# A change to a kernel

A Trainium2 kernel in Tile for eight cores. Each change is traced through the code before it is run; then its result is given, and at the end why.

## The reference

~~~python
import numpy as np
import jax
import jax.numpy as jnp
def _softmax(x, axis=-1):
    return jax.nn.softmax(x, axis=axis)
def _gelu(x):
    return jax.nn.gelu(x, approximate=True)
def _silu(x):
    return jax.nn.silu(x)
def _sigmoid(x):
    return jax.nn.sigmoid(x)
def _layernorm(x, axis=-1, eps=1e-05):
    m = jnp.mean(x, axis=axis, keepdims=True)
    v = jnp.var(x, axis=axis, keepdims=True)
    return (x - m) / jnp.sqrt(v + eps)
def _scatter_add(tgt, idx, src, axis=0):
    return tgt.at[idx].add(src)
def _segment_sum(src, seg, n):
    return jax.ops.segment_sum(src, seg, n)
kernel_name = 'mk_seq_postln_d1_jaxref_r4_360aa1'
def setup_float32(seed: int=0):
    np.random.seed(seed)
    _w = jnp.asarray
    def _L0_attn_setup():
        import math
        import jax, jax.numpy as jnp
        import numpy as np
        EPS_SUM = 1e-07
        EPS_NORM = 1e-12
        def _l2norm(x, axis):
            n = jnp.sqrt(jnp.sum(x * x, axis=axis, keepdims=True))
            return x / jnp.maximum(n, EPS_NORM)
        key = jax.random.key(0)
        ks = jax.random.split(key, 5)
        b, N, C = (4, 1024, 256)
        x = jax.random.normal(ks[0], (b, N, C), dtype=jnp.float32)
        Wqkv = jax.random.normal(ks[1], (C, 3 * C), dtype=jnp.float32) / math.sqrt(C)
        bqkv = jax.random.normal(ks[2], (3 * C,), dtype=jnp.float32) * 0.01
        Wln = jax.random.normal(ks[3], (C, C), dtype=jnp.float32) / math.sqrt(C)
        bln = jax.random.normal(ks[4], (C,), dtype=jnp.float32) * 0.01
        return {'x': x, 'Wqkv': Wqkv, 'bqkv': bqkv, 'Wln': Wln, 'bln': bln}
    _L0_attn_in = _L0_attn_setup()
    def _L0_ffn_setup():
        import jax, jax.numpy as jnp
        import numpy as np
        B, S, D = (4, 1024, 256)
        E, H = (16, 128)
        key = jax.random.key(0)
        k0, k1, k2, k3 = jax.random.split(key, 4)
        std = 1.0 / np.sqrt(D)
        input_tensor = jax.random.normal(k0, (B, S, D), dtype=jnp.float32)
        expert_sel = jax.random.normal(k1, (E, D), dtype=jnp.float32) * std
        keys = jax.random.normal(k2, (E, D, H), dtype=jnp.float32) * std
        values = jax.random.normal(k3, (E, H, D), dtype=jnp.float32) * (1.0 / np.sqrt(E * H))
        return {'input_tensor': input_tensor, 'expert_sel': expert_sel, 'keys': keys, 'values': values}
    _L0_ffn_in = _L0_ffn_setup()
    _d = {'L0_attn_x': _L0_attn_in['x'], 'L0_attn_Wqkv': _L0_attn_in['Wqkv'], 'L0_attn_bqkv': _L0_attn_in['bqkv'], 'L0_attn_Wln': _L0_attn_in['Wln'], 'L0_attn_bln': _L0_attn_in['bln'], 'L0_ffn_expert_sel': _L0_ffn_in['expert_sel'], 'L0_ffn_keys': _L0_ffn_in['keys'], 'L0_ffn_values': _L0_ffn_in['values']}
    _x0 = _d['L0_attn_x']
    _d['L0_attn_x'] = jax.random.normal(jax.random.fold_in(jax.random.key(0), 1), (8, 1024, 256), dtype=_x0.dtype)
    del _x0
    return _d
def reference_float32(L0_attn_x, L0_attn_Wqkv, L0_attn_bqkv, L0_attn_Wln, L0_attn_bln, L0_ffn_expert_sel, L0_ffn_keys, L0_ffn_values):
    def _L0_attn_ref(x, Wqkv, bqkv, Wln, bln):
        import math
        import jax, jax.numpy as jnp
        import numpy as np
        EPS_SUM = 1e-07
        EPS_NORM = 1e-12
        def _l2norm(x, axis):
            n = jnp.sqrt(jnp.sum(x * x, axis=axis, keepdims=True))
            return x / jnp.maximum(n, EPS_NORM)
        b, N, C = x.shape
        qkv = x @ Wqkv + bqkv
        q, k, v = jnp.split(qkv, 3, axis=2)
        q = q - q.mean(axis=2, keepdims=True)
        k = k - k.mean(axis=2, keepdims=True)
        q2 = q * q
        k2 = k * k
        q2 = q2 / (q2.sum(axis=2, keepdims=True) + EPS_SUM)
        q2 = _l2norm(q2, axis=-1)
        k2 = k2 / (k2.sum(axis=2, keepdims=True) + EPS_SUM)
        k2 = _l2norm(k2, axis=-2)
        kv = jnp.einsum('bnc,bnd->bcd', k2, v)
        t2 = jnp.einsum('bnc,bcd->bnd', q2, kv) / math.sqrt(N)
        return (v + t2) @ Wln + bln
    def _L0_ffn_ref(input_tensor, expert_sel, keys, values):
        import jax, jax.numpy as jnp
        import numpy as np
        B, S, D = (4, 1024, 256)
        E, H = (16, 128)
        sel = jax.nn.sigmoid(jnp.einsum('bsd,ed->bse', input_tensor, expert_sel))
        scores = jax.nn.relu(jnp.einsum('bsd,edh->bseh', input_tensor, keys))
        out = jnp.einsum('bseh,ehv,bse->bsv', scores, values, sel)
        return out
    x = L0_attn_x
    x = _layernorm(x + _L0_attn_ref(x, L0_attn_Wqkv, L0_attn_bqkv, L0_attn_Wln, L0_attn_bln), axis=-1)
    x = _layernorm(x + _L0_ffn_ref(x, L0_ffn_expert_sel, L0_ffn_keys, L0_ffn_values), axis=-1)
    return x
_drawn_inputs = setup_float32
def setup_float32(seed=0):
    import zlib
    import numpy as np
    out = dict(_drawn_inputs(seed))
    spreads = {}
    factors = {'L0_attn_bln': 8.0}
    for name, (base, spread) in spreads.items():
        noise = np.random.default_rng([zlib.crc32(name.encode()), seed]).standard_normal(out[name].shape)
        drawn = base * np.exp(spread * noise) if base else spread * noise
        out[name] = jnp.asarray(drawn.astype(out[name].dtype))
    for name, factor in factors.items():
        out[name] = (out[name] * factor).astype(out[name].dtype)
    return out
def setup_inputs():
    return {k: jnp.asarray(v).astype(jnp.bfloat16) for k, v in setup_float32(0).items()}
def reference(**inputs):
    out = reference_float32(**{k: v.astype(jnp.float32) for k, v in inputs.items()})
    return jax.tree.map(lambda v: v.astype(jnp.bfloat16), out)
~~~

## The kernel

This version passes the check below.

~~~python
import concourse.bass as bass
import concourse.tile as tile
from concourse import mybir
from concourse.libnrt import PhysicalAddress, logical_to_physical_core_id
from concourse.replica_groups import get_dma_mask_from_physical
P = 128
N = 1024
C = 256
T = N // P
E = 16
G = 4
PIECES = ((0, 2), (2, 2), (4, 1), (5, 1), (6, 1), (7, 1))
BF = mybir.dt.bfloat16
FP = mybir.dt.float32
ACT = mybir.ActivationFunctionType
ALU = mybir.AluOpType
def input_shard_spec():
    return {"L0_attn_x": (("core_a", "core_b", "hbm"), None, None)}
def _phys(arm, rank):
    base = arm.logical - arm.logical % 8
    return logical_to_physical_core_id(base + rank, arm.node_id_4, trn_type="TRN2")
def kernel(tc, ins, outs):
    nc = tc.nc
    x = ins["L0_attn_x"]
    wqkv = ins["L0_attn_Wqkv"]
    bqkv = ins["L0_attn_bqkv"]
    wln = ins["L0_attn_Wln"]
    bln = ins["L0_attn_bln"]
    esel = ins["L0_ffn_expert_sel"]
    keys = ins["L0_ffn_keys"]
    values = ins["L0_ffn_values"]
    out = outs[0]
    with (
        tc.sbuf_pool(name="cst", bufs=1) as cst,
        tc.sbuf_pool(name="wk", bufs=8) as wk,
        tc.psum_pool(name="pb", bufs=4) as pb,
        tc.tile_pool(name="dr", bufs=1, space=bass.MemoryType.DRAM) as dr,
    ):
        o_sb = [cst.tile([P, n, C], BF, name=f"o{p}") for p, (_, n) in enumerate(PIECES)]
        recv = [cst.tile([P, 7, n * C], BF, name=f"recv{p}") for p, (_, n) in enumerate(PIECES)]
        with tc.manual_schedule():
            _compute(tc, ins, cst, wk, pb, dr, o_sb)
        ov = out[:, :, :].rearrange("r (p t) c -> p r t c", t=T)
        with tc.collective(replica_groups=[list(range(8))], shared_outs=[r[:] for r in recv],
                           sems=len(PIECES)) as cc:
            for arm in tc.SwitchCoreId([mybir.EngineType.Pool, mybir.EngineType.SP]):
                rank = arm.logical % 8
                if rank == 0:
                    me = arm.pa.phys
                    inc = sum(bin(get_dma_mask_from_physical(_phys(arm, r), me)).count("1") for r in range(1, 8))
                    cc.wait_entry_barrier(synchronizes=[r[:] for r in recv])
                    for p, (t0, n) in enumerate(PIECES):
                        nc.sync.dma_start(out=ov[:, 0, t0:t0 + n, :], in_=o_sb[p][:])
                        cc.wait_inc(cc.sems[p], inc, acquire=[recv[p][:]])
                        nc.sync.dma_start(out=ov[:, 1:8, t0:t0 + n, :].rearrange("p r t c -> p r (t c)"),
                                          in_=recv[p][:])
                else:
                    dst = _phys(arm, 0)
                    pa = PhysicalAddress.from_phys(dst, node_id=arm.node_id_4)
                    mask = get_dma_mask_from_physical(arm.pa.phys, dst)
                    for p in range(len(PIECES)):
                        cc.remote_dma(recv[p][:, rank - 1, :], o_sb[p][:].rearrange("p t c -> p (t c)"),
                                      remote_sem=cc.sems[p], pid=pa.pnc, routing_id=pa.rid,
                                      dma_engine_mask=mask)
def _compute(tc, ins, cst, wk, pb, dr, o_sb):
    nc = tc.nc
    x, wqkv, bqkv = ins["L0_attn_x"], ins["L0_attn_Wqkv"], ins["L0_attn_bqkv"]
    wln, bln = ins["L0_attn_Wln"], ins["L0_attn_bln"]
    esel, keys, values = ins["L0_ffn_expert_sel"], ins["L0_ffn_keys"], ins["L0_ffn_values"]
    x_sb = [cst.tile([P, 2, C], BF, name=f"x_sb{g}") for g in range(G)]
    wq_sb = cst.tile([P, 2, C], BF, name="wq_sb")
    wk_sb = cst.tile([P, 2, C], BF, name="wk_sb")
    wv_sb = cst.tile([P, 2, C], BF, name="wv_sb")
    wln_sb = cst.tile([P, 2, C], BF, name="wln_sb")
    brow = cst.tile([P, 512], BF, name="brow")
    browc = cst.tile([P, 512], BF, name="browc")
    bvcol = cst.tile([P, 2], BF, name="bvcol")
    blnb = cst.tile([P, C], BF, name="blnb")
    es_sb = cst.tile([P, C], BF, name="es_sb")
    keys_sb = [cst.tile([P, 4, 2, P], BF, name=f"keys_sb{j}") for j in range(4)]
    val_sb = [cst.tile([P, 4, C], BF, name=f"val_sb{j}") for j in range(4)]
    ident = cst.tile([P, P], BF, name="ident")
    row0 = cst.tile([P, P], BF, name="row0")
    ones = cst.tile([P, 1], BF, name="ones")
    eps5 = cst.tile([P, 1], FP, name="eps5")
    mhalf = cst.tile([P, 2], FP, name="mhalf")
    selp = [cst.tile([P, P], BF, name=f"selp{g}") for g in range(G)]
    dum = cst.tile([P, 2], FP, name="dum")
    warm = cst.tile([P, 512], BF, name="warm")
    nc.gpsimd.memset(ident[:], 0.0)
    nc.gpsimd.affine_select(out=ident[:], in_=ident[:], compare_op=ALU.not_equal, fill=1.0,
                            base=0, pattern=[[-1, P]], channel_multiplier=1)
    nc.vector.memset(warm[:], 0.0)
    nc.vector.memset(eps5[:], 1e-5)
    nc.vector.memset(es_sb[:], 0.0)
    nc.vector.memset(browc[:], 0.0)
    nc.vector.memset(row0[:], 0.0)
    nc.vector.memset(row0[0:1, :], 1.0)
    nc.vector.memset(ones[:], 1.0)
    nc.vector.memset(mhalf[:], -0.5)
    xd = x[0].rearrange("(p t) c -> p t c", t=T)
    wd = wqkv[:, :].rearrange("(p k) n -> p k n", k=2)
    kd = keys[:, :, :].rearrange("e (p k) h -> p e k h", k=2)
    vd = values[:, :, :].rearrange("e h d -> h e d")
    nc.sync.dma_start(out=wk_sb[:], in_=wd[:, :, C:2 * C])
    nc.sync.dma_start(out=x_sb[0][:], in_=xd[:, 0:2, :])
    nc.sync.dma_start(out=brow[0:1, :], in_=bqkv[0:512].rearrange("(o n) -> o n", o=1))
    nc.sync.dma_start(out=x_sb[1][:], in_=xd[:, 2:4, :])
    nc.sync.dma_start(out=wv_sb[:], in_=wd[:, :, 2 * C:3 * C])
    nc.sync.dma_start(out=wln_sb[:], in_=wln[:, :].rearrange("(p k) n -> p k n", k=2))
    nc.sync.dma_start(out=x_sb[2][:], in_=xd[:, 4:6, :])
    nc.sync.dma_start(out=x_sb[3][:], in_=xd[:, 6:8, :])
    nc.sync.dma_start(out=wq_sb[:], in_=wd[:, :, 0:C])
    nc.sync.dma_start(out=es_sb[0:E, :], in_=esel[:, :])
    for j in range(4):
        nc.sync.dma_start(out=keys_sb[j][:], in_=kd[:, 4 * j:4 * j + 4])
    for j in range(4):
        nc.sync.dma_start(out=val_sb[j][:], in_=vd[:, 4 * j:4 * j + 4])
    nc.gpsimd.dma_start(out=bvcol[:], in_=bqkv[512:768].rearrange("(p k) -> p k", k=2))
    nc.gpsimd.dma_start(out=blnb[:], in_=bln[:].rearrange("(o n) -> o n", o=1).to_broadcast([P, C]))
    for g in range(G):
        nc.gpsimd.memset(selp[g][:], 0.0)
    nc.scalar.activation(out=dum[:, 0:1], in_=eps5[:], func=ACT.Sqrt)
    def warmup(n):
        ps = pb.tile([P, 512], FP, name="psw0", tag="acc0", bufs=1)
        for i in range(n):
            nc.tensor.matmul(ps[:], warm[:, 0:P], warm[:], start=True, stop=True)
    junk = cst.tile([P, C], BF, name="junk")
    def wsum(src, name):
        sm = cst.tile([P, 2], FP, name=f"{name}_sum")
        for k in range(2):
            nc.scalar.activation(out=junk[:], in_=src[:, k, :], func=ACT.Identity, accum_out=sm[:, k:k + 1])
        return sm
    def wcenter(dst, src, sm):
        for k in range(2):
            nc.vector.tensor_scalar(out=dst[:, k, :], in0=src[:, k, :], scalar1=sm[:, k:k + 1], scalar2=None,
                                    op0=ALU.subtract)
    def tomean(sm):
        nc.vector.tensor_scalar(out=sm[:], in0=sm[:], scalar1=1.0 / C, scalar2=None, op0=ALU.mult)
    def bsum(g):
        sm = cst.tile([1, 1], FP, name=f"brow_sum{g}")
        nc.vector.reduce_sum(out=sm[:], in_=brow[0:1, g * C:(g + 1) * C], axis=mybir.AxisListType.X)
        return sm
    def bcenter(g, sm):
        sl = slice(g * C, (g + 1) * C)
        nc.vector.tensor_scalar(out=browc[0:1, sl], in0=brow[0:1, sl], scalar1=sm[:], scalar2=None,
                                op0=ALU.subtract)
    wkc = cst.tile([P, 2, C], BF, name="wkc")
    wqc = cst.tile([P, 2, C], BF, name="wqc")
    xT = [cst.tile([P, 2, 512], BF, name=f"xT{h}") for h in range(2)]
    def xtrans(g):
        ps = pb.tile([P, 2, 2 * P], BF, name="psT", tag="tr", bufs=2)
        for i in range(2):
            for k in range(2):
                nc.tensor.transpose(ps[:, k, i * P:(i + 1) * P], x_sb[g][:, i, k::2], ident[:])
        return ps
    def xevac(g, ps, eng):
        dst = xT[g // 2][:, :, (g % 2) * 2 * P:(g % 2 + 1) * 2 * P]
        if eng is nc.scalar:
            nc.scalar.copy(out=dst, in_=ps[:])
        else:
            nc.vector.tensor_copy(out=dst, in_=ps[:])
    def xt(t, k):
        return xT[t // 4][:, k, (t % 4) * P:(t % 4 + 1) * P]
    k2n = cst.tile([P, T, C], BF, name="k2n")
    k4n = cst.tile([P, T, C], BF, name="k4n")
    vb = cst.tile([P, T, C], BF, name="vb")
    xb = cst.tile([P, T, C], FP, name="xb")
    xv = cst.tile([P, T, C], FP, name="xv")
    bvb = cst.tile([P, C], FP, name="bvb")
    wvp = cst.tile([P, 2, C], BF, name="wvp")
    kps, k2s, kss = {}, {}, {}
    def k_mm(g):
        ps = pb.tile([P, 2, C], FP, name="psk", tag="big", bufs=4)
        for i in range(2):
            for k in range(2):
                nc.tensor.matmul(ps[:, i, :], xt(2 * g + i, k), wkc[:, k, :], start=k == 0, stop=False)
            nc.tensor.matmul(ps[:, i, :], row0[:], browc[:, C:2 * C], start=False, stop=True)
        kps[g] = ps
    def k_sq(g):
        k2s[g] = wk.tile([P, 2, C], BF, name="k2", bufs=4)
        kss[g] = wk.tile([P, 2], FP, name="ks", bufs=4)
        for i in range(2):
            nc.scalar.activation(out=k2s[g][:, i, :], in_=kps[g][:, i, :], func=ACT.Square,
                                 accum_out=kss[g][:, i:i + 1])
    def k_beta(g):
        b = kss[g]
        nc.vector.tensor_scalar(out=b[:], in0=b[:], scalar1=1e-7, scalar2=None, op0=ALU.add)
        nc.vector.reciprocal(out=b[:], in_=b[:])
    def k_norm(g):
        for i in range(2):
            nc.vector.tensor_scalar(out=k2n[:, 2 * g + i, :], in0=k2s[g][:, i, :], scalar1=kss[g][:, i:i + 1],
                                    scalar2=None, op0=ALU.mult)
    def k_sq2(g):
        nc.scalar.activation(out=k4n[:, 2 * g:2 * g + 2, :], in_=k2n[:, 2 * g:2 * g + 2, :], func=ACT.Square)
    def xb_add(g):
        nc.gpsimd.tensor_tensor(out=xb[:, 2 * g:2 * g + 2, :], in0=x_sb[g][:],
                                in1=blnb[:].unsqueeze(1).to_broadcast([P, 2, C]), op=ALU.add)
    vps = {}
    def v_mm(g):
        ps = pb.tile([P, 2, C], FP, name="psvv", tag="big", bufs=4)
        for i in range(2):
            for k in range(2):
                nc.tensor.matmul(ps[:, i, :], xt(2 * g + i, k), wvp[:, k, :], start=k == 0, stop=k == 1)
        vps[g] = ps
    def v_ev(g):
        sl = slice(2 * g, 2 * g + 2)
        nc.vector.tensor_tensor(out=vb[:, sl, :], in0=vps[g][:], in1=bvb[:].unsqueeze(1).to_broadcast([P, 2, C]),
                                op=ALU.add)
        nc.gpsimd.tensor_tensor(out=xv[:, sl, :], in0=vb[:, sl, :], in1=xb[:, sl, :], op=ALU.add)
    acc = {}
    def kv_mm(g):
        if g == 0:
            for cb in range(2):
                acc[cb] = pb.tile([P, C], FP, name=f"pskv{cb}", tag=f"acc{cb}", bufs=1)
        for t in (2 * g, 2 * g + 1):
            for cb in range(2):
                nc.tensor.matmul(acc[cb][:], k2n[:, t, cb * P:(cb + 1) * P], vb[:, t, :],
                                 start=t == 0, stop=t == T - 1)
    def ks_mm(g):
        if g == 0:
            acc["s"] = pb.tile([P, 2], FP, name="psks", tag="tr", bufs=2)
        for t in (2 * g, 2 * g + 1):
            for cb in range(2):
                nc.tensor.matmul(acc["s"][:, cb:cb + 1], k4n[:, t, cb * P:(cb + 1) * P], ones[:],
                                 start=t == 0 and cb == 0, stop=t == T - 1 and cb == 1, skip_group_check=True)
    q2T = [cst.tile([P, 2, 512], BF, name=f"q2T{h}") for h in range(2)]
    q4T = [cst.tile([P, 2, 512], BF, name=f"q4T{h}") for h in range(2)]
    bq = cst.tile([P, 2], FP, name="bq")
    qps = {}
    def q_mm(h, cb):
        ps = pb.tile([P, 512], FP, name="psq", tag="big", bufs=4)
        for k in range(2):
            nc.tensor.matmul(ps[:], wqc[:, k, cb * P:(cb + 1) * P], xT[h][:, k, :], start=k == 0, stop=k == 1)
        qps[h, cb] = ps
    def q_sq(h, cb):
        nc.scalar.activation(out=q2T[h][:, cb, :], in_=qps[h, cb][:], func=ACT.Square, bias=bq[:, cb:cb + 1])
    def q_sq2(h, cb):
        nc.vector.tensor_tensor(out=q4T[h][:, cb, :], in0=q2T[h][:, cb, :], in1=q2T[h][:, cb, :], op=ALU.mult)
    alpha = cst.tile([P, T], FP, name="alpha")
    def a_mm(h):
        ps = pb.tile([P, 4], FP, name="ps4", tag="tr", bufs=2)
        for tt in range(4):
            for cb in range(2):
                nc.tensor.matmul(ps[:, tt:tt + 1], q4T[h][:, cb, tt * P:(tt + 1) * P], ones[:],
                                 start=cb == 0, stop=cb == 1)
        return ps
    def a_rec(h):
        a = alpha[:, 4 * h:4 * h + 4]
        nc.vector.tensor_scalar(out=a, in0=a, scalar1=1e-19, scalar2=None, op0=ALU.max)
        nc.vector.reciprocal(out=a, in_=a)
    warmup(5)
    wks = cst.tile([P, 2], FP, name="wk_sum")
    nc.scalar.activation(out=junk[:], in_=wk_sb[:, 0, :], func=ACT.Identity, accum_out=wks[:, 0:1])
    nc.vector.reduce_sum(out=wks[:, 1:2], in_=wk_sb[:, 1, :], axis=mybir.AxisListType.X)
    p0 = xtrans(0)
    xevac(0, p0, nc.scalar)
    bs1 = bsum(1)
    tomean(wks)
    tomean(bs1)
    wcenter(wkc, wk_sb, wks)
    bcenter(1, bs1)
    p1 = xtrans(1)
    xevac(1, p1, nc.vector)
    k_mm(0)
    bs0 = bsum(0)
    tomean(bs0)
    bcenter(0, bs0)
    k_sq(0)
    pst = pb.tile([P, 2, C], BF, name="pst", tag="tr", bufs=2)
    for kj in range(2):
        for ki in range(2):
            nc.tensor.transpose(pst[:, kj, ki * P:(ki + 1) * P], wv_sb[:, ki, kj::2], ident[:])
    wvT = cst.tile([P, 2, C], BF, name="wvT")
    nc.vector.tensor_copy(out=wvT[:], in_=pst[:])
    k_mm(1)
    psw = [pb.tile([P, C], FP, name=f"psw{ki}", tag="big", bufs=4) for ki in range(2)]
    for ki in range(2):
        for kj in range(2):
            nc.tensor.matmul(psw[ki][:], wvT[:, kj, ki * P:(ki + 1) * P], wln_sb[:, kj, :],
                             start=kj == 0, stop=kj == 1)
    nc.vector.tensor_copy(out=wvp[:, 0, :], in_=psw[0][:])
    nc.scalar.copy(out=wvp[:, 1, :], in_=psw[1][:])
    p2 = xtrans(2)
    xevac(2, p2, nc.vector)
    bvrep = cst.tile([P, 2, P], BF, name="bvrep")
    nc.gpsimd.tensor_copy(out=bvrep[:], in_=bvcol[:].unsqueeze(2).to_broadcast([P, 2, P]))
    for g in range(G):
        xb_add(g)
    psv = pb.tile([P, C], FP, name="psv", tag="acc1", bufs=1)
    for kj in range(2):
        nc.tensor.matmul(psv[:], bvrep[:, kj, :], wln_sb[:, kj, :], start=kj == 0, stop=kj == 1)
    nc.vector.tensor_copy(out=bvb[:], in_=psv[:])
    k_sq(1)
    k_beta(0)
    p3 = xtrans(3)
    k_norm(0)
    v_mm(0)
    xevac(3, p3, nc.scalar)
    k_sq2(0)
    wqs = wsum(wq_sb, "wq")
    v_ev(0)
    k_mm(2)
    k_beta(1)
    k_norm(1)
    v_mm(1)
    k_sq(2)
    k_sq2(1)
    k_mm(3)
    kv_mm(0)
    ks_mm(0)
    v_ev(1)
    tomean(wqs)
    wcenter(wqc, wq_sb, wqs)
    v_mm(2)
    k_sq(3)
    psb = pb.tile([P, 2], FP, name="psb", tag="tr", bufs=2)
    for cb in range(2):
        nc.tensor.matmul(psb[:, cb:cb + 1], browc[:, cb * P:(cb + 1) * P], row0[:, 0:1], start=True, stop=True)
    kv_mm(1)
    ks_mm(1)
    k_beta(2)
    nc.vector.tensor_copy(out=bq[:], in_=psb[:])
    k_norm(2)
    k_sq2(2)
    v_ev(2)
    q_mm(0, 0)
    q_sq(0, 0)
    k_beta(3)
    k_norm(3)
    k_sq2(3)
    v_mm(3)
    q_mm(0, 1)
    v_ev(3)
    q_sq2(0, 0)
    kv_mm(2)
    ks_mm(2)
    q_sq(0, 1)
    ks_mm(3)
    gam = cst.tile([P, 2], FP, name="gam")
    nc.scalar.activation(out=gam[:], in_=acc["s"][:], func=ACT.Sqrt)
    q_mm(1, 0)
    q_sq(1, 0)
    q_sq2(0, 1)
    nc.vector.tensor_scalar(out=gam[:], in0=gam[:], scalar1=1e-12, scalar2=32.0, op0=ALU.max, op1=ALU.mult)
    nc.vector.reciprocal(out=gam[:], in_=gam[:])
    q_mm(1, 1)
    pa0 = a_mm(0)
    q_sq(1, 1)
    kv_mm(3)
    q_sq2(1, 0)
    kvs = cst.tile([P, 2, C], BF, name="kvs")
    nc.scalar.activation(out=alpha[:, 0:4], in_=pa0[:], func=ACT.Sqrt)
    nc.scalar.activation(out=kvs[:, 0, :], in_=acc[0][:], func=ACT.Identity, scale=gam[:, 0:1])
    nc.vector.tensor_scalar(out=kvs[:, 1, :], in0=acc[1][:], scalar1=gam[:, 1:2], scalar2=None, op0=ALU.mult)
    a_rec(0)
    q_sq2(1, 1)
    esT = cst.tile([P, 2, P], BF, name="esT")
    pse = pb.tile([P, 2, P], BF, name="pse", tag="tr", bufs=2)
    for k in range(2):
        nc.tensor.transpose(pse[:, k, :], es_sb[:, k::2], ident[:])
    r16 = cst.tile([P, T, C], BF, name="r16")
    rs = cst.tile([P, T], FP, name="rs")
    rT = [cst.tile([P, 2, 2 * P], BF, name=f"rT{g}") for g in range(G)]
    tps, rr, mm = {}, {}, {}
    def t2_mm(g):
        if g == 0:
            tps[g] = [pb.tile([P, C], FP, name=f"pst2{i}", tag="big", bufs=4)[:] for i in range(2)]
        elif g == 1:
            ps = pb.tile([P, 2, C], FP, name="pst2", tag="big", bufs=4)
            tps[g] = [ps[:, i, :] for i in range(2)]
        else:
            ps = pb.tile([P, 2, C], FP, name="pst2a", tag=f"acc{g - 2}", bufs=1)
            tps[g] = [ps[:, i, :] for i in range(2)]
        for i in range(2):
            t = 2 * g + i
            for cb in range(2):
                nc.tensor.matmul(tps[g][i], q2T[t // 4][:, cb, (t % 4) * P:(t % 4 + 1) * P], kvs[:, cb, :],
                                 start=cb == 0, stop=cb == 1)
    def r_add(g):
        rr[g] = [wk.tile([P, C], FP, name="r", bufs=6) for i in range(2)]
        mm[g] = wk.tile([P, 2], FP, name="m", bufs=4)
        for i in range(2):
            t = 2 * g + i
            nc.vector.scalar_tensor_tensor(out=rr[g][i][:], in0=tps[g][i], scalar=alpha[:, t:t + 1],
                                           in1=xv[:, t, :], op0=ALU.mult, op1=ALU.add, accum_out=mm[g][:, i:i + 1])
        nc.vector.tensor_scalar(out=mm[g][:], in0=mm[g][:], scalar1=-1.0 / C, scalar2=None, op0=ALU.mult)
    def r_center(g, engs):
        for i in range(2):
            t = 2 * g + i
            if engs[i] is nc.vector:
                nc.vector.tensor_scalar(out=r16[:, t, :], in0=rr[g][i][:], scalar1=mm[g][:, i:i + 1], scalar2=None,
                                        op0=ALU.add)
            else:
                nc.scalar.activation(out=r16[:, t, :], in_=rr[g][i][:], func=ACT.Identity, bias=mm[g][:, i:i + 1])
    def r_trans(g):
        ps = pb.tile([P, 2, 2 * P], BF, name="psT2", tag="tr", bufs=2)
        for i in range(2):
            for k in range(2):
                nc.tensor.transpose(ps[:, k, i * P:(i + 1) * P], r16[:, 2 * g + i, k::2], ident[:])
        return ps
    def r_stat(g):
        mv = wk.tile([P, 2, 2], FP, name="mv", bufs=4)
        sts = [wk.tile([P, 6], FP, name="st") for i in range(2)]
        for i in range(2):
            nc.vector.bn_stats(out=sts[i][:], in_=r16[:, 2 * g + i, :])
        for i in range(2):
            nc.vector.bn_aggr(out=mv[:, i, :], in_=sts[i][:])
        a = rs[:, 2 * g:2 * g + 2]
        nc.vector.tensor_scalar(out=a, in0=mv[:, :, 1], scalar1=1e-5, scalar2=None, op0=ALU.add)
        nc.gpsimd.tensor_tensor(out=a, in0=a, in1=mhalf[:], op=ALU.pow)
    seld = [dr.tile([E, 2, P], BF, name=f"seld{g}") for g in range(G)]
    selB = [cst.tile([P, E, 2 * P], BF, name=f"selB{g}") for g in range(G)]
    lps, sgs = {}, {}
    def lg_mm(g):
        ps = pb.tile([P, 2, E], FP, name="psl", tag="tr", bufs=2)
        for i in range(2):
            for k in range(2):
                nc.tensor.matmul(ps[:, i, :], rT[g][:, k, i * P:(i + 1) * P], esT[:, k, 0:E],
                                 start=k == 0, stop=k == 1)
        lps[g] = ps
    def lg_sig(g):
        sgs[g] = wk.tile([P, 2, E], FP, name="sg", bufs=4)
        for i in range(2):
            t = 2 * g + i
            nc.scalar.activation(out=sgs[g][:, i, :], in_=lps[g][:, i, :], func=ACT.Sigmoid, scale=rs[:, t:t + 1])
    def lg_mul(g):
        for i in range(2):
            t = 2 * g + i
            nc.vector.tensor_scalar(out=selp[g][:, i:2 * E:2], in0=sgs[g][:, i, :], scalar1=rs[:, t:t + 1],
                                    scalar2=None, op0=ALU.mult)
    def sel_out(g):
        psx = pb.tile([P, P], BF, name="psx", tag="tr", bufs=2)
        nc.tensor.transpose(psx[:], selp[g][:], ident[:])
        selT = wk.tile([2 * E, P], BF, name="selT", bufs=4)
        nc.vector.tensor_copy(out=selT[:], in_=psx[0:2 * E, :])
        nc.sync.dma_start(out=seld[g][:].rearrange("e i n -> (e i) n"), in_=selT[:])
        for j in range(4):
            src = seld[g][4 * j:4 * j + 4].rearrange("(o e) i n -> o e (i n)", o=1)
            nc.sync.dma_start(out=selB[g][:, 4 * j:4 * j + 4, :], in_=src.to_broadcast([P, 4, 2 * P]))
    hs = [cst.tile([P, E, 2 * P], BF, name=f"hs{g}") for g in range(G)]
    def f1(g, j):
        ps = pb.tile([P, 2, 2 * P], FP, name="psf", tag="big", bufs=4)
        for i in range(2):
            e = 2 * j + i
            for k in range(2):
                nc.tensor.matmul(ps[:, i, :], keys_sb[e // 4][:, e % 4, k, :], rT[g][:, k, :],
                                 start=k == 0, stop=k == 1)
        nc.scalar.activation(out=hs[g][:, 2 * j:2 * j + 2, :], in_=ps[:], func=ACT.Relu)
    def gate(g, j):
        sl = slice(2 * j, 2 * j + 2)
        nc.vector.tensor_tensor(out=hs[g][:, sl, :], in0=hs[g][:, sl, :], in1=selB[g][:, sl, :], op=ALU.mult)
    def f2acc(t):
        return pb.tile([P, C], FP, name="pso", tag=f"acc{t % 2}", bufs=1)
    def f2(ps, t, e0, e1):
        g, i = divmod(t, 2)
        for e in range(e0, e1):
            nc.tensor.matmul(ps[:], hs[g][:, e, i * P:(i + 1) * P], val_sb[e // 4][:, e % 4, :],
                             start=e == 0, stop=e == E - 1)
    ln = {}
    def ln_a(ps, t):
        y = wk.tile([P, C], FP, name="y", bufs=4)
        nc.vector.scalar_tensor_tensor(out=y[:], in0=r16[:, t, :], scalar=rs[:, t:t + 1], in1=ps[:],
                                       op0=ALU.mult, op1=ALU.add)
        st = wk.tile([P, 6], FP, name="st2")
        mv = wk.tile([P, 2], FP, name="mv2")
        nc.vector.bn_stats(out=st[:], in_=y[:])
        nc.vector.bn_aggr(out=mv[:], in_=st[:])
        ln[t] = (y, mv)
        if t < 2:
            sd = wk.tile([P, 1], FP, name="sd")
            nc.vector.tensor_scalar(out=sd[:], in0=mv[:, 1:2], scalar1=1e-5, scalar2=None, op0=ALU.add)
            nc.gpsimd.tensor_tensor(out=sd[:], in0=sd[:], in1=mhalf[:, 0:1], op=ALU.pow)
            ln[t] = (y, mv, sd)
    def ln_b(t):
        p = [i for i, (t0, n) in enumerate(PIECES) if t0 <= t < t0 + n][0]
        if t < 2:
            y, mv, sd = ln[t]
        else:
            y, mv = ln[t]
            sd = wk.tile([P, 1], FP, name="sd")
            nc.scalar.activation(out=sd[:], in_=mv[:, 1:2], func=ACT.Sqrt, bias=eps5[:])
            nc.vector.reciprocal(out=sd[:], in_=sd[:])
        nc.vector.tensor_scalar(out=o_sb[p][:, t - PIECES[p][0], :], in0=y[:], scalar1=mv[:, 0:1],
                                scalar2=sd[:], op0=ALU.subtract, op1=ALU.mult)
    DV, AC = nc.vector, nc.scalar
    t2_mm(0)
    r_add(0)
    t2_mm(1)
    pa1 = a_mm(1)
    nc.scalar.copy(out=esT[:], in_=pse[:])
    r_center(0, (DV, DV))
    nc.scalar.activation(out=alpha[:, 4:8], in_=pa1[:], func=ACT.Sqrt)
    nc.scalar.activation(out=dum[:, 1:2], in_=eps5[:], func=ACT.Sigmoid)
    t2_mm(2)
    t2_mm(3)
    for k in range(2):
        p = pb.tile([P, 2 * P], BF, name="psT2", tag="tr", bufs=2)
        for i in range(2):
            nc.tensor.transpose(p[:, i * P:(i + 1) * P], r16[:, i, k::2], ident[:])
        if k:
            nc.scalar.copy(out=rT[0][:, k, :], in_=p[:])
        else:
            nc.vector.tensor_copy(out=rT[0][:, k, :], in_=p[:])
    f1(0, 0)
    r_stat(0)
    f1(0, 1)
    lg_mm(0)
    r_add(1)
    f1(0, 2)
    lg_sig(0)
    r_center(1, (DV, DV))
    lg_mul(0)
    f1(0, 3)
    f1(0, 4)
    f1(0, 5)
    sel_out(0)
    p = r_trans(1)
    nc.vector.tensor_copy(out=rT[1][:], in_=p[:])
    a_rec(1)
    r_stat(1)
    f1(0, 6)
    r_add(2)
    f1(0, 7)
    f1(1, 0)
    lg_mm(1)
    r_center(2, (DV, DV))
    f1(1, 1)
    f1(1, 2)
    lg_sig(1)
    lg_mul(1)
    f1(1, 3)
    f1(1, 4)
    p = r_trans(2)
    nc.vector.tensor_copy(out=rT[2][:], in_=p[:])
    f1(1, 5)
    sel_out(1)
    r_stat(2)
    f1(1, 6)
    f1(1, 7)
    ps0 = f2acc(0)
    for j in range(4):
        f1(2, j)
        if j == 0:
            lg_mm(2)
        gate(0, 2 * j)
        gate(0, 2 * j + 1)
        if j == 2:
            lg_sig(2)
        if j == 3:
            lg_mul(2)
            r_add(3)
        f2(ps0, 0, 4 * j, 4 * j + 4)
    ps1 = f2acc(1)
    f1(2, 4)
    r_center(3, (AC, AC))
    ln_a(ps0, 0)
    f2(ps1, 1, 0, 4)
    f1(2, 5)
    sel_out(2)
    p = r_trans(3)
    nc.scalar.copy(out=rT[3][:], in_=p[:])
    gate(1, 0)
    gate(1, 1)
    ln_b(0)
    f2(ps1, 1, 4, 8)
    f1(2, 6)
    r_stat(3)
    lg_mm(3)
    gate(1, 2)
    gate(1, 3)
    f2(ps1, 1, 8, 12)
    f1(2, 7)
    gate(1, 4)
    gate(1, 5)
    f2(ps1, 1, 12, 16)
    ps0 = f2acc(2)
    f2(ps0, 2, 0, 8)
    ln_a(ps1, 1)
    lg_sig(3)
    nc.scalar.activation(out=dum[:, 0:1], in_=eps5[:], func=ACT.Sqrt)
    gate(1, 6)
    gate(1, 7)
    lg_mul(3)
    sel_out(3)
    ln_b(1)
    f2(ps0, 2, 8, 16)
    for j in range(3):
        gate(2, j)
    ps1 = f2acc(3)
    f2(ps1, 3, 0, E)
    ln_a(ps0, 2)
    for j in range(3, 6):
        gate(2, j)
    ln_b(2)
    for j in range(6, 8):
        gate(2, j)
    ps0 = f2acc(4)
    for j in range(4):
        f1(3, j)
        f2(ps0, 4, 4 * j, 4 * j + 4)
        if j == 0:
            ln_a(ps1, 3)
        if j == 1:
            ln_b(3)
        gate(3, j)
    ps1 = f2acc(5)
    for j in range(4):
        f1(3, 4 + j)
        f2(ps1, 5, 4 * j, 4 * j + 4)
        if j == 0:
            ln_a(ps0, 4)
        if j == 1:
            ln_b(4)
        gate(3, 4 + j)
    for t in (6, 7):
        ps0 = f2acc(t)
        f2(ps0, t, 0, E)
        ln_a(ps1, t - 1)
        ln_b(t - 1)
        ps1 = ps0
    ln_a(ps1, 7)
    ln_b(7)
~~~

## The check

Each version is built for the chip and then run in the instruction-level simulator with its race detector on. The run must end, and the outputs must be finite and agree with the reference within bounds. A version can fail by a data race, a semaphore race, a deadlock, NaN or inf, wrong values, a read of memory that it has not written, or a refusal by the build. The simulator fills memory that was never written with NaN and refuses most reads of bytes that still belong to an earlier tile. Tile gives a tile its slot at its first write; tiles of one tag take their slots in the order in which the code first writes them, while other ready work may be reordered; a deadlock over slots is found when the kernel is built.

## Change 1, to the kernel above

~~~diff
--- before.py
+++ after.py
@@ -98,14 +98,16 @@
     nc.vector.memset(row0[0:1, :], 1.0)
     nc.vector.memset(ones[:], 1.0)
     nc.vector.memset(mhalf[:], -0.5)
+    half = cst.tile([P, 4], FP, name="half")
+    nc.vector.memset(half[:], 0.5)
     xd = x[0].rearrange("(p t) c -> p t c", t=T)
     wd = wqkv[:, :].rearrange("(p k) n -> p k n", k=2)
     kd = keys[:, :, :].rearrange("e (p k) h -> p e k h", k=2)
     vd = values[:, :, :].rearrange("e h d -> h e d")
+    nc.sync.dma_start(out=x_sb[0][:], in_=xd[:, 0:2, :])
     nc.sync.dma_start(out=wk_sb[:], in_=wd[:, :, C:2 * C])
-    nc.sync.dma_start(out=x_sb[0][:], in_=xd[:, 0:2, :])
+    nc.sync.dma_start(out=x_sb[1][:], in_=xd[:, 2:4, :])
     nc.sync.dma_start(out=brow[0:1, :], in_=bqkv[0:512].rearrange("(o n) -> o n", o=1))
-    nc.sync.dma_start(out=x_sb[1][:], in_=xd[:, 2:4, :])
     nc.sync.dma_start(out=wv_sb[:], in_=wd[:, :, 2 * C:3 * C])
     nc.sync.dma_start(out=wln_sb[:], in_=wln[:, :].rearrange("(p k) n -> p k n", k=2))
     nc.sync.dma_start(out=x_sb[2][:], in_=xd[:, 4:6, :])
@@ -121,10 +123,10 @@
     for g in range(G):
         nc.gpsimd.memset(selp[g][:], 0.0)
     nc.scalar.activation(out=dum[:, 0:1], in_=eps5[:], func=ACT.Sqrt)
+    wps = pb.tile([P, 512], FP, name="psw0", tag="acc0", bufs=1)
     def warmup(n):
-        ps = pb.tile([P, 512], FP, name="psw0", tag="acc0", bufs=1)
         for i in range(n):
-            nc.tensor.matmul(ps[:], warm[:, 0:P], warm[:], start=True, stop=True)
+            nc.tensor.matmul(wps[:], warm[:, 0:P], warm[:], start=True, stop=True)
     junk = cst.tile([P, C], BF, name="junk")
     def wsum(src, name):
         sm = cst.tile([P, 2], FP, name=f"{name}_sum")
@@ -171,17 +173,25 @@
     wvp = cst.tile([P, 2, C], BF, name="wvp")
     kps, k2s, kss = {}, {}, {}
     def k_mm(g):
-        ps = pb.tile([P, 2, C], FP, name="psk", tag="big", bufs=4)
+        if g == 0:
+            ps = [pb.tile([P, C], FP, name=f"psk{i}", tag="big", bufs=4)[:] for i in range(2)]
+        else:
+            pk = pb.tile([P, 2, C], FP, name="psk", tag="big", bufs=4)
+            ps = [pk[:, i, :] for i in range(2)]
         for i in range(2):
             for k in range(2):
-                nc.tensor.matmul(ps[:, i, :], xt(2 * g + i, k), wkc[:, k, :], start=k == 0, stop=False)
-            nc.tensor.matmul(ps[:, i, :], row0[:], browc[:, C:2 * C], start=False, stop=True)
+                nc.tensor.matmul(ps[i], xt(2 * g + i, k), wkc[:, k, :], start=k == 0, stop=False)
+            if g:
+                nc.tensor.matmul(ps[i], row0[:], browc[:, C:2 * C], start=False, stop=True)
+        if g == 0:
+            for i in range(2):
+                nc.tensor.matmul(ps[i], row0[:], browc[:, C:2 * C], start=False, stop=True)
         kps[g] = ps
     def k_sq(g):
         k2s[g] = wk.tile([P, 2, C], BF, name="k2", bufs=4)
         kss[g] = wk.tile([P, 2], FP, name="ks", bufs=4)
         for i in range(2):
-            nc.scalar.activation(out=k2s[g][:, i, :], in_=kps[g][:, i, :], func=ACT.Square,
+            nc.scalar.activation(out=k2s[g][:, i, :], in_=kps[g][i], func=ACT.Square,
                                  accum_out=kss[g][:, i:i + 1])
     def k_beta(g):
         b = kss[g]
@@ -249,19 +259,21 @@
         a = alpha[:, 4 * h:4 * h + 4]
         nc.vector.tensor_scalar(out=a, in0=a, scalar1=1e-19, scalar2=None, op0=ALU.max)
         nc.vector.reciprocal(out=a, in_=a)
-    warmup(5)
+    warmup(4)
+    p0 = xtrans(0)
     wks = cst.tile([P, 2], FP, name="wk_sum")
     nc.scalar.activation(out=junk[:], in_=wk_sb[:, 0, :], func=ACT.Identity, accum_out=wks[:, 0:1])
     nc.vector.reduce_sum(out=wks[:, 1:2], in_=wk_sb[:, 1, :], axis=mybir.AxisListType.X)
-    p0 = xtrans(0)
     xevac(0, p0, nc.scalar)
+    tomean(wks)
+    wcenter(wkc, wk_sb, wks)
+    warmup(1)
+    p1 = xtrans(1)
+    warmup(1)
+    xevac(1, p1, nc.scalar)
     bs1 = bsum(1)
-    tomean(wks)
     tomean(bs1)
-    wcenter(wkc, wk_sb, wks)
     bcenter(1, bs1)
-    p1 = xtrans(1)
-    xevac(1, p1, nc.vector)
     k_mm(0)
     bs0 = bsum(0)
     tomean(bs0)
@@ -336,25 +348,23 @@
     kv_mm(2)
     ks_mm(2)
     q_sq(0, 1)
+    q_mm(1, 0)
     ks_mm(3)
     gam = cst.tile([P, 2], FP, name="gam")
     nc.scalar.activation(out=gam[:], in_=acc["s"][:], func=ACT.Sqrt)
-    q_mm(1, 0)
     q_sq(1, 0)
-    q_sq2(0, 1)
     nc.vector.tensor_scalar(out=gam[:], in0=gam[:], scalar1=1e-12, scalar2=32.0, op0=ALU.max, op1=ALU.mult)
     nc.vector.reciprocal(out=gam[:], in_=gam[:])
+    q_sq2(0, 1)
+    kv_mm(3)
     q_mm(1, 1)
     pa0 = a_mm(0)
-    q_sq(1, 1)
-    kv_mm(3)
-    q_sq2(1, 0)
     kvs = cst.tile([P, 2, C], BF, name="kvs")
-    nc.scalar.activation(out=alpha[:, 0:4], in_=pa0[:], func=ACT.Sqrt)
     nc.scalar.activation(out=kvs[:, 0, :], in_=acc[0][:], func=ACT.Identity, scale=gam[:, 0:1])
     nc.vector.tensor_scalar(out=kvs[:, 1, :], in0=acc[1][:], scalar1=gam[:, 1:2], scalar2=None, op0=ALU.mult)
+    nc.scalar.activation(out=alpha[:, 0:4], in_=pa0[:], func=ACT.Sqrt)
+    q_sq(1, 1)
     a_rec(0)
-    q_sq2(1, 1)
     esT = cst.tile([P, 2, P], BF, name="esT")
     pse = pb.tile([P, 2, P], BF, name="pse", tag="tr", bufs=2)
     for k in range(2):
@@ -486,14 +496,11 @@
     DV, AC = nc.vector, nc.scalar
     t2_mm(0)
     r_add(0)
+    nc.scalar.copy(out=esT[:], in_=pse[:])
+    nc.scalar.activation(out=dum[:, 1:2], in_=eps5[:], func=ACT.Sigmoid)
     t2_mm(1)
-    pa1 = a_mm(1)
-    nc.scalar.copy(out=esT[:], in_=pse[:])
     r_center(0, (DV, DV))
-    nc.scalar.activation(out=alpha[:, 4:8], in_=pa1[:], func=ACT.Sqrt)
-    nc.scalar.activation(out=dum[:, 1:2], in_=eps5[:], func=ACT.Sigmoid)
     t2_mm(2)
-    t2_mm(3)
     for k in range(2):
         p = pb.tile([P, 2 * P], BF, name="psT2", tag="tr", bufs=2)
         for i in range(2):
@@ -502,9 +509,16 @@
             nc.scalar.copy(out=rT[0][:, k, :], in_=p[:])
         else:
             nc.vector.tensor_copy(out=rT[0][:, k, :], in_=p[:])
+    t2_mm(3)
+    q_sq2(1, 0)
+    q_sq2(1, 1)
     f1(0, 0)
     r_stat(0)
     f1(0, 1)
+    pa1 = a_mm(1)
+    s4b = cst.tile([P, 4], FP, name="s4b")
+    nc.vector.tensor_copy(out=s4b[:], in_=pa1[:])
+    nc.gpsimd.tensor_tensor(out=alpha[:, 4:8], in0=s4b[:], in1=half[:], op=ALU.pow)
     lg_mm(0)
     r_add(1)
     f1(0, 2)
@@ -535,7 +549,6 @@
     nc.vector.tensor_copy(out=rT[2][:], in_=p[:])
     f1(1, 5)
     sel_out(1)
-    r_stat(2)
     f1(1, 6)
     f1(1, 7)
     ps0 = f2acc(0)
@@ -545,11 +558,13 @@
             lg_mm(2)
         gate(0, 2 * j)
         gate(0, 2 * j + 1)
+        if j == 0:
+            r_stat(2)
         if j == 2:
             lg_sig(2)
         if j == 3:
+            r_add(3)
             lg_mul(2)
-            r_add(3)
         f2(ps0, 0, 4 * j, 4 * j + 4)
     ps1 = f2acc(1)
     f1(2, 4)
@@ -558,37 +573,38 @@
     f2(ps1, 1, 0, 4)
     f1(2, 5)
     sel_out(2)
-    p = r_trans(3)
-    nc.scalar.copy(out=rT[3][:], in_=p[:])
     gate(1, 0)
     gate(1, 1)
     ln_b(0)
     f2(ps1, 1, 4, 8)
+    p = r_trans(3)
+    nc.scalar.copy(out=rT[3][:], in_=p[:])
     f1(2, 6)
     r_stat(3)
-    lg_mm(3)
     gate(1, 2)
     gate(1, 3)
     f2(ps1, 1, 8, 12)
+    lg_mm(3)
     f1(2, 7)
     gate(1, 4)
     gate(1, 5)
     f2(ps1, 1, 12, 16)
     ps0 = f2acc(2)
-    f2(ps0, 2, 0, 8)
+    f2(ps0, 2, 0, 12)
     ln_a(ps1, 1)
     lg_sig(3)
     nc.scalar.activation(out=dum[:, 0:1], in_=eps5[:], func=ACT.Sqrt)
     gate(1, 6)
     gate(1, 7)
+    f2(ps0, 2, 12, E)
     lg_mul(3)
-    sel_out(3)
     ln_b(1)
-    f2(ps0, 2, 8, 16)
     for j in range(3):
         gate(2, j)
     ps1 = f2acc(3)
-    f2(ps1, 3, 0, E)
+    f2(ps1, 3, 0, 8)
+    sel_out(3)
+    f2(ps1, 3, 8, E)
     ln_a(ps0, 2)
     for j in range(3, 6):
         gate(2, j)
@@ -603,7 +619,8 @@
             ln_a(ps1, 3)
         if j == 1:
             ln_b(3)
-        gate(3, j)
+        if j > 1:
+            gate(3, j - 2)
     ps1 = f2acc(5)
     for j in range(4):
         f1(3, 4 + j)
@@ -612,12 +629,18 @@
             ln_a(ps0, 4)
         if j == 1:
             ln_b(4)
-        gate(3, 4 + j)
-    for t in (6, 7):
-        ps0 = f2acc(t)
-        f2(ps0, t, 0, E)
-        ln_a(ps1, t - 1)
-        ln_b(t - 1)
-        ps1 = ps0
-    ln_a(ps1, 7)
+        if j == 1 or j == 2:
+            gate(3, 2 * j)
+            gate(3, 2 * j + 1)
+    gate(3, 6)
+    gate(3, 7)
+    ln_a(ps1, 5)
+    ln_b(5)
+    ps0 = f2acc(6)
+    f2(ps0, 6, 0, E)
+    ln_a(ps0, 6)
+    ln_b(6)
+    ps0 = f2acc(7)
+    f2(ps0, 7, 0, E)
+    ln_a(ps0, 7)
     ln_b(7)
~~~

### Trace

1. Hunks in order.
   - `half`, a new [P,4] fp32 constant set to 0.5. The loads of `x_sb[0]`, `x_sb[1]`, `wk_sb` and `brow` are permuted.
   - The warm-up tile becomes one `wps`, tag acc0.
   - `k_mm(0)` uses two [P,C] tiles of tag big and issues its bias matmuls last. `kps[g]` becomes a list.
   - Opening: `warmup(4)` and two `warmup(1)`; `xtrans(0)` is earlier; `xevac(1)` is on ScalarE.
   - Middle: `q_mm(1, 0)`, `kv_mm(3)`, `q_sq(1, 1)` and the first alpha Sqrt move; `q_sq2(1, *)` goes later.
   - The t2 phase: `esT` copy and Sigmoid dummy earlier, `t2_mm(3)` and `a_mm(1)` later; `alpha[:, 4:8]` now comes through `s4b` and a GpSimd pow.
   - Expert phase: `r_stat(2)`, `lg_mul(2)`, `r_trans(3)`, `lg_mm(3)` and `sel_out(3)` move; `f2` of token tile 2 is split at 12, tile 3 at 8.
   - Tail: the `gate(3, *)` calls are delayed and the last loop is unrolled.

2. `half` and loads. `nc.vector.memset(half[:], 0.5)` fills all four columns before the pow. Each permuted DMA still precedes every reader of its buffer. `s4b` and `half` add 64 bytes per partition, so no space sum is needed.

3. `wps`. Does holding it across three calls block tag acc0, which has one slot? The next acc0 tile is `acc[0]`, first written in `kv_mm(0)`, well after the last `warmup(1)`. Every `wps` matmul has start and stop, and nothing reads it. `warm` is memset earlier. The release follows accesses that all precede `kv_mm(0)` in the code, so no cycle arises.

4. `k_mm(0)` accumulation. Both groups are open at once: start for i=0, then start for i=1, then two bias matmuls with `start=False`. The Trainium skill's PSUM page says a first_mm clears the bits of a whole bank on the quadrants written, so two open groups in one bank would lose the first sum. Do they share a bank? For g=0 they are two separate tiles `psk0` and `psk1`, and a PSUM tile is padded to one bank. The clear for i=1 cannot touch i=0. For g>0 the tile is shared, but `if g:` closes i=0 before i=1 starts, and a later clear changes bits, not data. The consumer `in_=kps[g][i]` gets a [P,C] access pattern in both branches.

5. Tag big, four slots. First tiles: psk0, psk1, psk(1), psw0, then psw1 as fifth. psw1 needs psk0 free, whose reader `k_sq(0)` stands before `k_mm(1)`. psvv(0) needs psk1, also read by `k_sq(0)`. The next, k_mm(2), needs psk(1), read by `k_sq(1)` earlier. v_mm(1) and k_mm(3) need the psw pair, copied earlier.
   Later: v2, q00, v3, q01, then q10 needs v2 (`v_ev(2)`, earlier); q11 needs q00 (`q_sq(0, 0)`); t2_mm(0) needs v3 and q01, read by `v_ev(3)` and `q_sq(0, 1)`; t2_mm(1) needs q10 (`q_sq(1, 0)`); f1(0,0) needs q11 (`q_sq(1, 1)`, now before `a_rec(0)`). f1(0,1) and f1(0,2) need the t2_mm(0) pair, read by `r_add(0)`; f1(0,3) needs t2_mm(1), read by `r_add(1)` before f1(0,2). All releases precede.

6. Opening. `k_mm(0)` reads xT columns from `xevac(0)`, `wkc` from `wcenter`, and `browc` from `bcenter(1, bs1)`, all before it. `tomean(wks)` still follows both halves of the sum.

7. Middle. `a_mm(0)` reads q4T[0], written by `q_sq2(0, 0)` and `q_sq2(0, 1)`; the latter now sits before `kv_mm(3)`, thus before `pa0 = a_mm(0)`. The gam Sqrt follows `ks_mm(3)`, the kvs reads follow `kv_mm(3)` and the reciprocal of gam. `a_rec(0)` follows the Sqrt into alpha[:, 0:4].

8. Tag tr, two slots. Order: psks, psb, pa0, pse, psT2(k=0), psT2(k=1), pa1, psl0, psx0, psT2(1), psl1, psT2(2), psx1, psl2, psx2, psT2(3), psl3, psx3. psks is long-lived, but the gam Sqrt precedes pa0, and psb's copy comes earlier. Is pse released before k=1 needs it? `nc.scalar.copy(out=esT[:], in_=pse[:])` now follows `r_add(0)`, ahead of both transposes. pa1 and psl0 need the two psT2 copies, which precede. psx0 needs pa1, read by the `s4b` copy. psT2(1) needs psl0, read by `lg_sig(0)`; psl1 needs psx0's copy; psx1 needs psl1, read by `lg_sig(1)`. psT2(3) needs psl2, read at j == 2 by `lg_sig(2)`; psl3 needs psx2's copy, psx3 needs psT2(3)'s copy and psl3 is read by `lg_sig(3)`. No tile waits on a later reader.

9. New alpha path. GpSimd cannot touch PSUM; its operands are `s4b`, `half` and `alpha`, all SBUF, with VectorE doing the PSUM read. Shapes are [P,4] on all three. `a_mm(1)` needs q4T[1]: `q_sq2(1, 0)` and `q_sq2(1, 1)` follow t2_mm(3), before it. Base values are sums of squares, so a power of 0.5 equals the old Sqrt; `a_rec(1)` then clamps and inverts. First readers of columns 4..7 are `r_add(2)`, after `a_rec(1)`; `r_add(1)` uses only columns 2 and 3. A pow with the same operand kinds is present in `r_stat`.

10. Tags acc0 and acc1. t2_mm(2) needs `acc[0]`, read by kvs; t2_mm(3) needs `acc[1]`, likewise. `r_add(2)` precedes `f2acc(0)`'s first write. `r_add(3)`, at j == 3, precedes `f2acc(1)`'s first write. Then ln_a(0) precedes tile 2's f2, ln_a(1) tile 3's, ln_a(2) tile 4's, ln_a(3) at j == 0 tile 5's, ln_a(4) tile 6's and `ln_a(ps1, 5)` tile 7's.

11. Statistics. `r_stat(2)` at j == 0 precedes `lg_sig(2)` at j == 2, the first use of rs columns 4 and 5. `lg_mul(2)` still precedes `sel_out(2)`. `r_trans(3)` follows `r_center(3, (AC, AC))`; rT[3] is copied before `lg_mm(3)`, and `r_stat(3)` before `lg_sig(3)`. `lg_mul(3)` precedes `sel_out(3)`.

12. Gating against f2. Gate index j covers experts 2j and 2j+1. Tile 2 belongs to hs[1]: `f2(ps0, 2, 0, 12)` needs gates 0..5, and `gate(1, 5)` stands before it; experts 12..15 run after gates 6 and 7. Tile 3 follows all eight.
    For group 3: first loop j=0,1 issue none, j=2 issues gate 0, j=3 gate 1. Second loop j=1 gives 2 and 3, with f1(3,5) done; j=2 gives 4 and 5; after the loop come 6 and 7. Each is gated once, after its f1 and before `f2(ps0, 6, 0, E)`. Tiles 4 and 5 read hs[2], whose gates 0..7 finish before `f2acc(4)`. selB[3] is loaded in `sel_out(3)`, ahead of gate(3,0).

13. Tail and work tiles. `ln_b(5)` follows `ln_a(ps1, 5)`, and 6 and 7 follow their own. Tag y has four slots and at most about two live. Tag r has six; `r_add(3)` needs the pair read by `r_center(0)`. The pieces sent are all written.

14. Weighing. No fault was found. The riskiest new access is the interleaved pair of open groups in `k_mm(0)`, closed by the two separate `pb.tile([P, C], ...)` banks. Next is the pow path, closed by the `s4b` copy and the later `a_rec(1)`. The forecast is a pass.

Verdict before the run: it passes the check (chance of passing: 92 in 100).

### Result

The version passed the check.

## Why change 1 passed

A near version gave wrong values:

~~~text
AssertionError: relative error 1.037933e-01 > 2e-2
assert 0.10379327904638747 < 0.02
~~~

From that version to this one:

~~~diff
--- before.py
+++ after.py
@@ -124,8 +124,8 @@
         nc.gpsimd.memset(selp[g][:], 0.0)
     nc.scalar.activation(out=dum[:, 0:1], in_=eps5[:], func=ACT.Sqrt)
+    wps = pb.tile([P, 512], FP, name="psw0", tag="acc0", bufs=1)
     def warmup(n):
-        ps = pb.tile([P, 512], FP, name="psw0", tag="acc0", bufs=1)
         for i in range(n):
-            nc.tensor.matmul(ps[:], warm[:, 0:P], warm[:], start=True, stop=True)
+            nc.tensor.matmul(wps[:], warm[:, 0:P], warm[:], start=True, stop=True)
     junk = cst.tile([P, C], BF, name="junk")
     def wsum(src, name):
@@ -262,11 +262,13 @@
     warmup(4)
     p0 = xtrans(0)
-    xevac(0, p0, nc.vector)
     wks = cst.tile([P, 2], FP, name="wk_sum")
     nc.scalar.activation(out=junk[:], in_=wk_sb[:, 0, :], func=ACT.Identity, accum_out=wks[:, 0:1])
     nc.vector.reduce_sum(out=wks[:, 1:2], in_=wk_sb[:, 1, :], axis=mybir.AxisListType.X)
+    xevac(0, p0, nc.scalar)
     tomean(wks)
     wcenter(wkc, wk_sb, wks)
+    warmup(1)
     p1 = xtrans(1)
+    warmup(1)
     xevac(1, p1, nc.scalar)
     bs1 = bsum(1)
@@ -352,10 +354,10 @@
     nc.scalar.activation(out=gam[:], in_=acc["s"][:], func=ACT.Sqrt)
     q_sq(1, 0)
-    q_sq2(0, 1)
     nc.vector.tensor_scalar(out=gam[:], in0=gam[:], scalar1=1e-12, scalar2=32.0, op0=ALU.max, op1=ALU.mult)
     nc.vector.reciprocal(out=gam[:], in_=gam[:])
+    q_sq2(0, 1)
     kv_mm(3)
+    q_mm(1, 1)
     pa0 = a_mm(0)
-    q_mm(1, 1)
     kvs = cst.tile([P, 2, C], BF, name="kvs")
     nc.scalar.activation(out=kvs[:, 0, :], in_=acc[0][:], func=ACT.Identity, scale=gam[:, 0:1])
@@ -500,7 +502,4 @@
     r_center(0, (DV, DV))
     t2_mm(2)
-    q_sq2(1, 0)
-    q_sq2(1, 1)
-    t2_mm(3)
     for k in range(2):
         p = pb.tile([P, 2 * P], BF, name="psT2", tag="tr", bufs=2)
@@ -511,4 +510,7 @@
         else:
             nc.vector.tensor_copy(out=rT[0][:, k, :], in_=p[:])
+    t2_mm(3)
+    q_sq2(1, 0)
+    q_sq2(1, 1)
     f1(0, 0)
     r_stat(0)
@@ -580,8 +582,8 @@
     f1(2, 6)
     r_stat(3)
-    lg_mm(3)
     gate(1, 2)
     gate(1, 3)
     f2(ps1, 1, 8, 12)
+    lg_mm(3)
     f1(2, 7)
     gate(1, 4)
@@ -589,5 +591,5 @@
     f2(ps1, 1, 12, 16)
     ps0 = f2acc(2)
-    f2(ps0, 2, 0, E)
+    f2(ps0, 2, 0, 12)
     ln_a(ps1, 1)
     lg_sig(3)
@@ -595,4 +597,5 @@
     gate(1, 6)
     gate(1, 7)
+    f2(ps0, 2, 12, E)
     lg_mul(3)
     ln_b(1)
@@ -627,8 +630,10 @@
         if j == 1:
             ln_b(4)
-        gate(3, 2 + j)
+        if j == 1 or j == 2:
+            gate(3, 2 * j)
+            gate(3, 2 * j + 1)
     gate(3, 6)
+    gate(3, 7)
     ln_a(ps1, 5)
-    gate(3, 7)
     ln_b(5)
     ps0 = f2acc(6)
~~~

The easiest place to break is the early start of token tile 2's second-layer matmuls. `f2` with t=2 gives `g, i = divmod(t, 2)` = 1, 0, so it reads `hs[1]`, which `gate(1, j)` multiplies in place by `selB[1]` for experts 2j and 2j+1.

At `f2(ps0, 2, 0, 12)` gates 0 to 5 of group 1 have been written in the code, so experts 0 to 11 are gated. `f2(ps0, 2, 12, E)` stands after `gate(1, 6)` and `gate(1, 7)`, which cover experts 12 to 15.

The near version had `f2(ps0, 2, 0, E)` before those two gates. Tile derives dependencies from the order in which the code accesses a tile, so the read of experts 12 to 15 came first, and the gates became later writes that had to wait for it. Everything was ordered and initialised, so there was no race and no NaN. Tile 2 summed four of 16 experts without their selection factor, and the run reported `relative error 1.037933e-01 > 2e-2`. Tile 3 followed both gates, so the fault is confined to tile 2, 128 of each core's 1024 rows.

The deciding rule is code order of read and in-place write. It comes from the code and Tile's dependency tracking; the message gives only the size.

The trace in hindsight. The forecast was right. Step 12 decided it: it sets "`f2(ps0, 2, 0, 12)` needs gates 0..5" against the code and leaves experts 12..15 for after gates 6 and 7, exactly the line the near version lacked. Step 14 ranked the open groups of `k_mm(0)` as riskiest, while the near failure lay in the gating that step 12 had already closed. The pass settles at the build the slot orders of steps 5, 8 and 10, and in the simulator the values through the pow path of step 9; on a chip they are not run. No step rested on left-out lines.

To carry over. When matmuls are hoisted past in-place updates of their operand, map each matmul's index range to the updates already written above it; Tile keeps the code order of a read and an in-place write of the same data, so a read placed too early gives finite wrong values and no race.
